# A change to a kernel

A Trainium2 kernel in Tile. Each change is traced through the code before it is run; then its result is given, and at the end why.

## The inputs

The reference program's inputs, by name, type and shape:

~~~text
L0_attn_x: float32 [4, 512, 1024]
L0_ffn_W_base: float32 [1024, 1024]
L0_ffn_b_base: float32 [1024]
L0_ffn_W_gate: float32 [8, 1024]
L0_ffn_A: float32 [8, 16, 1024]
L0_ffn_B: float32 [8, 1024, 16]
L1_attn_wq_a: float32 [256, 1024]
L1_attn_q_a_ln_w: float32 [256]
L1_attn_wq_b: float32 [4096, 256]
L1_attn_wkv_a: float32 [128, 1024]
L1_attn_kv_a_ln_w: float32 [64]
L1_attn_wkv_b: float32 [6144, 64]
L1_attn_wo: float32 [1024, 4096]
L1_ffn_W: float32 [1024, 1024]
L1_ffn_b: float32 [1024]
L1_ffn_A: float32 [8, 16, 1024]
L1_ffn_B: float32 [8, 1024, 16]
L1_ffn_router_W: float32 [8, 1024]
L1_ffn_router_b: float32 [8]
~~~

## The kernel

This version passes the check below. Parts that the changes do not touch are left out, as marked.

~~~python
import math
from contextlib import ExitStack
import concourse.bass as bass
import concourse.tile as tile
from concourse import mybir
from concourse.masks import make_causal_mask, make_identity
from concourse._compat import with_exitstack
F32 = mybir.dt.float32
FR = mybir.dt.float32r
AF = mybir.ActivationFunctionType
ALU = mybir.AluOpType
AX = mybir.AxisListType
PSUM = bass.MemoryType.PSUM
DRAM = bass.MemoryType.DRAM
P = 128
NB, S, D = 4, 512, 1024
NT = NB * S // P
TPB = S // P
ND = D // P
E, R = 8, 16
ER = E * R
H, NOPE, ROPE, VD, KVR, QR = 32, 64, 64, 128, 64, 256
HG = 8
NG = H // HG
HQ = 4
Q_START, Q_END = 34 + 144 + 1, S - 1
LORA_SCALE = 32 / 16
# ... lines 28 to 34 stand in the diff
KINDS = ("b11", "t1", "t2", "b22", "t3", "b21", "t4")
@with_exitstack
def block_kernel(ctx: ExitStack, tc: tile.TileContext, a: dict, out: bass.AP):
    nc = tc.nc
    V, A, G, T = nc.vector, nc.scalar, nc.gpsimd, nc.tensor
    const = ctx.enter_context(tc.tile_pool(name="const", bufs=1))
    small = ctx.enter_context(tc.tile_pool(name="small", bufs=3))
    dram = ctx.enter_context(tc.tile_pool(name="scratch", bufs=1, space=DRAM))
    xpool = tc.tile_pool(name="xres", bufs=1, side="right")
    xp = xpool.__enter__()
    x = xp.tile([P, NT, D], F32, name="x")
    x_in = a["x"].rearrange("(t p) d -> p t d", p=P)
    for j in range(TPB):
        for n in range(NB):
            t = n * TPB + j
            nc.sync.dma_start(out=x[:, t, :], in_=x_in[:, t, :])
    first = const.tile([P, 1], F32, name="first")
    V.memset(first, 1.0)
    A.activation(first, first, AF.Sqrt)
    epsilons = {}
    for eps in (1e-5, 1e-6):
        epsilons[eps] = const.tile([P, 1], F32, name=f"eps{len(epsilons)}")
        V.memset(epsilons[eps], eps)
    ident = const.tile([P, P], F32, name="ident")
    make_identity(nc, ident)
# ... lines 60 to 71 stand in the diff
        root = small.tile([P, n], F32, name="root")
        rooted[0] = A.activation(root, v, AF.Sqrt, bias=epsilons[eps])
        y = small.tile([P, n], F32, name="y")
        V.reciprocal(y, root)
        t = small.tile([P, n], F32, name="nt")
        V.scalar_tensor_tensor(out=t, in0=y, scalar=-0.5, in1=y, op0=ALU.mult, op1=ALU.mult)
        V.scalar_tensor_tensor(out=t, in0=v, scalar=eps, in1=t, op0=ALU.add, op1=ALU.mult)
        y2 = small.tile([P, n], F32, name=name, bufs=bufs)
        V.scalar_tensor_tensor(out=y2, in0=t, scalar=1.5, in1=y, op0=ALU.add, op1=ALU.mult)
        return y2
    def statistics(xs, tag="", bufs=3, junk=()):
        n = len(xs)
        mv = small.tile([P, n, 2], F32, name=f"mv{tag}", bufs=bufs)
        for k, xt in enumerate(xs):
            if k < len(junk):
                nm = small.tile([P, 1], F32, name="nm")
                A.activation(junk[k], xt, AF.Identity, scale=-1.0 / D, accum_out=nm)
                sq = small.tile([P, 1], F32, name="sq")
                A.activation(junk[k], xt, AF.Square, bias=nm, accum_out=sq)
                V.tensor_scalar(mv[:, k, 0:1], nm, -1.0, None, ALU.mult)
                V.tensor_scalar(mv[:, k, 1:2], sq, 1.0 / D, None, ALU.mult)
                continue
            st = small.tile([P, 2, 6], F32, name="st")
            for c in range(2):
                V.bn_stats(st[:, c, :], xt[:, c * 512 : (c + 1) * 512])
            V.bn_aggr(mv[:, k, :], st)
        return mv, rsqrt(mv[:, :, 1], n, 1e-5, f"rstd{tag}", bufs)
    def statistic(mv, xt, k):
        st = small.tile([P, 2, 6], F32, name="st")
        for c in range(2):
            V.bn_stats(st[:, c, :], xt[:, c * 512 : (c + 1) * 512])
        V.bn_aggr(mv[:, k, :], st)
    def normalise(dst, xt, mv, rstd, k, eng=None):
        return (eng or V).tensor_scalar(dst, xt, mv[:, k, 0:1], rstd[:, k : k + 1], ALU.subtract, ALU.mult)
    def split_psum(hi, lo, src):
        A.copy(hi, src)
        V.tensor_tensor(lo, src, f32(hi), ALU.subtract)
    def matmul3(ps, ah, al, bh, bl, start, stop, **kw):
        T.matmul(ps, lhsT=al, rhs=bh, start=start, stop=False, **kw)
        T.matmul(ps, lhsT=ah, rhs=bl, start=False, stop=False, **kw)
        T.matmul(ps, lhsT=ah, rhs=bh, start=False, stop=stop, **kw)
    def transposed(h, pools, ptp, sums=None):
        hp_, lp_ = pools
        hi = hp_.tile([P, ND, P], FR, name="hTh")
        lo = lp_.tile([P, ND, P], FR, name="hTl")
        for half in range(2):
            pt = ptp.tile([P, 4, P], F32, name="pt")
            for c in range(4):
                ch = half * 4 + c
                T.transpose(pt[:, c, :], h[:, ch * P : (ch + 1) * P], ident)
            part = slice(half * 4, half * 4 + 4)
            split_psum(hi[:, part, :], lo[:, part, :], pt)
            if sums is not None:
                dst, r0, r1 = sums
                V.tensor_reduce(dst[:, part, :], pt[:, :, r0:r1], AX.X, ALU.add)
        return hi, lo
    def broadcast_rows(pool, src, n, name):
        t = pool.tile([P, n], F32, name=name)
        nc.sync.dma_start(out=t, in_=src.partition_broadcast(P))
        return t
    def load_split(pool, stage, src, shape, name, eng=None):
        raw = stage.tile(shape, F32, name="stage")
        nc.sync.dma_start(out=raw, in_=src)
        hi = pool.tile(shape, FR, name=f"{name}_h")
        lo = pool.tile(shape, FR, name=f"{name}_l")
        A.copy(hi, raw)
        split = (eng or V).tensor_tensor(lo, raw, f32(hi), ALU.subtract)
        if eng is G:
            behind_split[0] = split
        return hi, lo
    behind_split = [None]
# ... lines 143 to 148 stand in the diff
        hTAp = aside.enter_context(tc.tile_pool(name="a_hTA", bufs=1))
        WAp = aside.enter_context(tc.tile_pool(name="a_WA", bufs=NQA))
        hTA = hTAp.tile([P, GA, S], F32, name="hTA")
        hTB = hTBp.tile([P, GB, S], F32, name="hTB")
# ... lines 153 to 245 stand in the diff
            with tc.tile_pool(name="b_st", bufs=bufs, side="right") as stage:
                for ch in chunks:
# ... lines 248 to 260 stand in the diff
                if k % 2 and k // 2 < NB:
                    statistic(mv, x[:, k // 2 * TPB, :], k // 2)
            stats0 = {0: (mv, rsqrt(mv[:, :, 1], NB, 1e-5, "rstd", 3))}
            aside.close()
            hp = wpools.enter_context(tc.tile_pool(name="b_h", bufs=2, side="right"))
            w0q = wpools.enter_context(tc.tile_pool(name="b_wB", bufs=1, side="right"))
            load_w0(w0q, range(ND // 2, ND), 3, (G, G))
            early = []
            for n in range(2):
                early.append(hp.tile([P, D], F32, name="h"))
                done = normalise(early[n], x[:, n * TPB, :], *stats0[0], n)
# ... lines 272 to 277 stand in the diff
        po = [pop.tile([P, 512], F32, name="po") for _ in cols[part]]
        for chunks in (range(ND),) if not in_halves else (range(ND // 2), range(ND // 2, ND)):
            for ps, (c0, c1) in zip(po, cols[part]):
                for ch in chunks:
                    wh, wl = w[ch]
                    matmul3(ps[:, 0 : c1 - c0], hh[:, ch, :], hl[:, ch, :], wh[:, c0:c1],
                            wl[:, c0:c1], start=(ch == 0), stop=(ch == ND - 1),
                            skip_group_check=in_halves)
        return po
    def weigh(po, rw, ptp, wk):
        hw = wk.tile([P, E, R], F32, name="hw")
        V.tensor_tensor(hw, po[0][:, 0:ER].rearrange("p (e r) -> p e r", e=E),
                        rw.unsqueeze(2).to_broadcast([P, E, R]), ALU.mult)
        pt = ptp.tile([P, 4, P], F32, name="pt")
        T.transpose(pt[:, 0, :], hw.rearrange("p e r -> p (e r)"), ident)
        hwh = wk.tile([P, P], FR, name="hwh")
        hwl = wk.tile([P, P], FR, name="hwl")
        split_psum(hwh, hwl, pt[:, 0, :])
        return hwh, hwl
    def finish(xt, po, hw, cols, bt, to=None):
        at = 0
        first = cols[-1][1] - D
        for s, (c0, c1) in enumerate(cols):
            skip = first if s == 0 else 0
            n = c1 - c0 - skip
            matmul3(po[s][:, skip : c1 - c0], hw[0], hw[1], bt[0][:, at : at + n],
                    bt[1][:, at : at + n], start=False, stop=True, skip_group_check=True)
            done = V.tensor_tensor(xt[:, at : at + n], xt[:, at : at + n],
                                   po[s][:, skip : c1 - c0], ALU.add)
            if to is not None:
                nc.sync.dma_start(out=to[:, at : at + n], in_=xt[:, at : at + n])
            at += n
        return done
    LAST = slice(2, 3)
    order = [n * TPB + j for j in range(TPB) for n in range(NB)]
    x_d = [[dram.tile([P, 512], F32, name=f"x_d{t}_{k}") for k in range(2)] for t in range(NT)]
    rawp = ctx.enter_context(tc.tile_pool(name="raw", bufs=1))
    NA = QR + KVR + ROPE
    wA = []
    def split_shared(pool, ch):
        r = rawA[:, ch * NA : (ch + 1) * NA]
        h, l = (pool.tile([P, NA], FR, name=f"wA{ch}{k}") for k in "hl")
        A.copy(h, r)
        G.tensor_tensor(l, r, f32(h), ALU.subtract)
        wA.append((h, l))
    whole = [(kind, s) for kind in KINDS for s in range(2)
             if kind[0] == "b" and (s or kind == "b11")]
    w1_d = {(kind, s): dram.tile([P, 2 - ((kind, s) in whole), ND // 2, W1B], F32,
                                 name=f"w1_{kind}{s}") for kind in KINDS for s in range(2)}
    def fetch_w1(room, u):
        c, s = divmod(u, 2)
        for k in range(2):
            nc.sync.dma_start(out=room[:, 2 * k * W1B : 2 * (k + 1) * W1B],
                              in_=a["w1"][c + k * ND // 2][:, 2 * s * W1B : 2 * (s + 1) * W1B])
    def prepare_w1(room, u):
        c, s = divmod(u, 2)
        b11, b12, b21, b22 = (room[:, k * W1B : (k + 1) * W1B] for k in range(4))
        for kind, to, a0, a1 in (("t1", b11, b12, b11), ("b22", b22, None, None),
# ... lines 336 to 339 left out
            if a0 is not None:
                V.tensor_tensor(to, a0, a1, ALU.subtract)
            n = 4 + 2 * (len(kept) % 3)
            kept.append((kind, s, c))
            h, l = (room[:, (n + k) * W1B : (n + k + 1) * W1B].bitcast(FR) for k in range(2))
            A.copy(h, to)
            G.tensor_tensor(l, to, f32(h), ALU.subtract)
# ... lines 347 to 355 left out
    stats1, hts1, c1 = {}, {}, ExitStack()
    order1 = order[:1] + [1, 2] + [t for t in order[1:] if t not in (1, 2, 3)]
    order1.insert(6, 3)
    def turn1(s, ptp):
        h = hp1.tile([P, D], F32, name="h")
        n, j = divmod(order1[s], TPB)
        normalise(h, x[:, order1[s], :], *stats1[j], n)
        return transposed(h, (hTh1, hTl1), ptp)
    with tc.tile_pool(name="b_hTh", bufs=2) as hTh, \
            tc.tile_pool(name="b_hTl", bufs=2) as hTl, tc.tile_pool(name="b_w", bufs=1) as bwp, \
            tc.tile_pool(name="b_work", bufs=2) as wk, \
            tc.tile_pool(name="b_pt", bufs=2, space=PSUM) as ptp, \
            tc.tile_pool(name="b_po", bufs=6, space=PSUM) as pop:
        with tc.tile_pool(name="b_stB", bufs=1) as stage:
            b0h, b0l = load_split(bwp, stage, a["b0T"], [P, D], "b0", G)
        bias0 = broadcast_rows(bwp, a["b0"], D, "bias0")
        def route(lg):
            def best(values):
                m = small.tile([P, 1], F32, name="best")
                V.tensor_reduce(m, values, AX.X, ALU.max)
                eq = wk.tile([P, E], F32, name="eq")
                V.scalar_tensor_tensor(out=eq, in0=values, scalar=m, in1=rank,
                                       op0=ALU.is_equal, op1=ALU.mult)
                k = small.tile([P, 1], F32, name="key")
                V.tensor_reduce(k, eq, AX.X, ALU.max)
                one = wk.tile([P, E], F32, name="one")
# ... lines 382 to 384 left out
            rest = wk.tile([P, E], F32, name="rest")
            V.scalar_tensor_tensor(out=rest, in0=one1, scalar=NEG, in1=lg, op0=ALU.mult, op1=ALU.add)
            m2, one2 = best(rest)
            e2 = small.tile([P, 1], F32, name="e2")
            V.tensor_tensor(e2, m2, m1, ALU.subtract)
            A.activation(e2, e2, AF.Exp)
            w1 = small.tile([P, 1], F32, name="w1")
            V.tensor_scalar(w1, e2, 1.0, None, ALU.add)
            V.reciprocal(w1, w1)
            w2 = small.tile([P, 1], F32, name="w2")
            V.tensor_tensor(w2, e2, w1, ALU.mult)
            rw = wk.tile([P, E], F32, name="rw")
            V.tensor_scalar(rw, one1, w1, None, ALU.mult)
            V.scalar_tensor_tensor(out=rw, in0=one2, scalar=w2, in1=rw, op0=ALU.mult, op1=ALU.add)
            return rw
        def routed(po):
            lg = wk.tile([P, E], F32, name="lg")
            V.tensor_copy(lg, po[0][:, ER : ER + E])
            return route(lg)
        def turn0(s):
# ... lines 405 to 407 left out
            else:
                h = hp.tile([P, D], F32, name="h")
                normalise(h, x[:, t, :], *stats0[s // NB], s % NB)
            return transposed(h, (hTh, hTl), ptp)
        hts = {0: turn0(0), 1: turn0(1)}
        po = {0: base(hts[0], w0, W0_COLS, pop, slice(0, 3), True)}
# ... lines 414 to 416 left out
        for s, t in enumerate(order):
            if s + 1 < NT:
                po[s + 1] = base(hts[s + 1], w0, W0_COLS, pop, slice(0, 1))
            q, k = divmod(s, NB)
            hw = weigh(po[s], routed(po[s]), ptp, wk) if s + 1 < NT else hw_last
            if s + 1 < NT:
                po[s + 1] += base(hts[s + 1], w0, W0_COLS, pop, slice(1, 2))
            for i in range(NB):
# ... lines 425 to 427 left out
                if 1 <= Q < TPB:
                    if i == 0:
                        mvs0[Q] = small.tile([P, NB, 2], F32, name="mv", bufs=3)
                    with tc.issue_after(done.ins):
                        statistic(mvs0[Q], x[:, i * TPB + Q, :], i)
                    if i == NB - 1:
                        stats0[Q] = mvs0[Q], rsqrt(mvs0[Q][:, :, 1], NB, 1e-5, "rstd", 3)
            if s + 2 < NT:
                hts[s + 2] = turn0(s + 2)
            if s == NT - 1:
                hts1[1] = turn1(1, ptp)
            with tc.issue_after(behind_split[0].ins):
                G.tensor_tensor(x[:, t, :], x[:, t, :], bias0, ALU.add)
            if s == NT - 2:
                hw_last = weigh(po[s + 1], routed(po[s + 1]), ptp, wk)
            if s + 1 < NT:
                po[s + 1] += base(hts[s + 1], w0, W0_COLS, pop, LAST)
            if s == NT - 2:
                wpools.close()
                hTh1 = c1.enter_context(tc.tile_pool(name="c1_hTh", bufs=2, side="right"))
                hTl1 = c1.enter_context(tc.tile_pool(name="c1_hTl", bufs=2, side="right"))
                hp1 = c1.enter_context(tc.tile_pool(name="c1_h", bufs=2, side="right"))
                hts1[0] = turn1(0, ptp)
# ... lines 451 to 453 left out
            if s in (10, 11, 12, 13):
                kind, half = whole[s - 10]
                row, col = int(kind[1]) - 1, int(kind[2]) - 1
                at = (2 * half + col) * W1B
                with tc.issue_after(kept_x.ins):
                    nc.sync.dma_start(out=w1_d[kind, half][:, 0],
# ... lines 460 to 480 left out
    slots = [ctx.enter_context(tc.tile_pool(name="slots", bufs=1))] * 2
# ... lines 482 to 489 left out
    G.memset(causal, 0.0)
    make_causal_mask(nc, causal[:, S - P : S], -NEG)
    def fetch_query(qd):
        hs = slice(qd * HQ, (qd + 1) * HQ)
# ... lines 494 to 500 left out
        G.memset(wk_, 0.0)
        for c in range(2):
            nc.sync.dma_start(out=pe[:, c], in_=a["wqpT"][:, c, hs, :])
        for k in range(2):
            rows = slice(k * NOPE, (k + 1) * NOPE)
            pair = slice(qd * HQ + k, (qd + 1) * HQ, 2)
            nc.sync.dma_start(out=wqn[rows], in_=a["wqn"][:, pair, :])
            nc.sync.dma_start(out=wk_[rows, :, k * KVR : (k + 1) * KVR], in_=a["wk"][:, pair, :])
        return pe, wqn, wk_
    def prepare_query(fetched, psp, name="po"):
# ... lines 511 to 514 left out
        G.tensor_tensor(wl[:, :, :, NOPE:P], pe, f32(wh[:, :, :, NOPE:P]), ALU.subtract)
        ps = psp.tile([P, 2, HQ, KVR], F32, name=name)
        for c in range(2):
            for i in range(0, HQ, 2):
                T.matmul(ps[:, c, i : i + 2, :], lhsT=wqn[:, i // 2, c * P : (c + 1) * P],
                         rhs=wk_[:, i // 2, :], start=True, stop=True)
        split_psum(wh[:, :, :, 0:NOPE], wl[:, :, :, 0:NOPE], ps)
# ... lines 522 to 537 left out
    NU = len(units)
    queries, probs, pTs, contexts, wouts = {}, {}, {}, {}, {}
    lo_, hi_, mid = slice(NOPE, NOPE + 32), slice(NOPE + 32, P), slice(NOPE, P)
    def query(u, psp, name):
# ... lines 542 to 544 left out
        ps = psp.tile([P, S], F32, name=name)
        for c in range(2):
            matmul3(ps, wh[:, c, i % HQ, :], wl[:, c, i % HQ, :], q[:, 0, c, :], q[:, 1, c, :],
                    start=(c == 0), stop=(c == 1))
        queries[u] = ps
    def rotate_query(u):
        ps = queries[u]
        f = qp.tile([P, S], F32, name="qf")
        A.copy(f, ps)
        t2 = qp.tile([P, S], F32, name="t2", bufs=1)
        V.tensor_tensor(t2[lo_], ps[hi_], ropeT[hi_, 1, :], ALU.mult)
        V.tensor_tensor(t2[hi_], ps[lo_], ropeT[lo_, 1, :], ALU.mult)
        G.tensor_tensor(f[mid], f[mid], ropeT[mid, 0, :], ALU.mult)
        G.tensor_tensor(f[mid], f[mid], t2[mid], ALU.add)
        queries[u] = f
    def split_query(u):
# ... lines 561 to 564 left out
        G.tensor_tensor(l, f[:, P:S], f32(h), ALU.subtract)
        queries[u] = f, h, l
    wqs, batches = {}, {}
    with tc.tile_pool(name="c1_w", bufs=1, side="right") as wap, \
            tc.tile_pool(name="c1_work", bufs=2) as wk, \
            tc.tile_pool(name="c1_pt", bufs=2, space=PSUM) as ptp, \
            tc.tile_pool(name="c1_pq", bufs=3, space=PSUM) as pqp, \
            tc.tile_pool(name="c1_pn", bufs=2, space=PSUM) as pnp, \
            tc.tile_pool(name="c1_pw", bufs=1, space=PSUM) as pwp:
        for ch in range(1, ND):
            split_shared(wap, ch)
        qlnw = wk.tile([P, 2], F32, name="qlnw", bufs=1)
        nc.sync.dma_start(out=qlnw, in_=a["q_ln"].rearrange("(c p) -> p c", p=P))
        V.tensor_scalar(qlnw, qlnw, -SM_SCALE, None, ALU.mult)
        kvlnw = wk.tile([P, KVR], F32, name="kvlnw", bufs=1)
        nc.sync.dma_start(out=kvlnw, in_=a["kv_ln"].partition_broadcast(P))
        ropeN = wk.tile([P, 2, TPB, ROPE], F32, name="ropeN", bufs=1)
        nc.sync.dma_start(out=ropeN, in_=a["ropeN"])
        def project(s, hts):
# ... lines 584 to 590 left out
            junk = wk.tile([P, QR], F32, name="junk")
            A.activation(junk, pq[:, 0:QR], AF.Square, scale=QR ** -0.5, accum_out=ss[:, 0:1])
            A.activation(junk[:, 0:KVR], pq[:, QR : QR + KVR], AF.Square, scale=KVR ** -0.5,
                         accum_out=ss[:, 1:2])
            rs = rsqrt(ss, 2, 1e-6)
            qn = wk.tile([P, QR], F32, name="qn")
            kf = wk.tile([P, P], F32, name="kf")
            A.mul(qn, pq[:, 0:QR], rs[:, 0:1])
            V.scalar_tensor_tensor(out=kf[:, 0:KVR], in0=pq[:, QR : QR + KVR],
                                   scalar=rs[:, 1:2], in1=kvlnw, op0=ALU.mult, op1=ALU.mult)
            pe = QR + KVR
            half = ROPE // 2
            t1 = wk.tile([P, ROPE], F32, name="kt1")
            V.tensor_tensor(t1, pq[:, pe : pe + ROPE], ropeN[:, 0, j, :], ALU.mult)
            t2 = wk.tile([P, ROPE], F32, name="kt2")
            V.tensor_tensor(t2[:, 0:half], pq[:, pe + half : pe + ROPE],
                            ropeN[:, 1, j, 0:half], ALU.mult)
            V.tensor_tensor(t2[:, half:ROPE], pq[:, pe : pe + half],
                            ropeN[:, 1, j, half:ROPE], ALU.mult)
            V.tensor_tensor(kf[:, KVR:P], t1, t2, ALU.add)
            return qn, kf
        def keep(s, qk):
            qn, kf = qk
            b, j = divmod(order1[s], TPB)
            at = slice(j * P, (j + 1) * P)
            nc.sync.dma_start(out=k_d[b][:, j, :], in_=kf[:, 0:KVR])
            pn = pnp.tile([P, 3, P], F32, name="pn")
            for c in range(2):
                T.transpose(pn[:, c, :], qn[:, c * P : (c + 1) * P], ident)
            T.transpose(pn[:, 2, :], kf, ident)
            qT = wk.tile([P, 2, 2, P], FR, name="qT")
            for c in range(2):
                w = qlnw[:, c : c + 1]
                A.mul(qT[:, 0, c, :], pn[:, c, :], w)
                V.scalar_tensor_tensor(out=qT[:, 1, c, :], in0=pn[:, c, :], scalar=w,
                                       in1=f32(qT[:, 0, c, :]), op0=ALU.mult, op1=ALU.subtract)
            nc.sync.dma_start(out=q_d[b][:, :, :, at], in_=f32(qT))
            kT = wk.tile([P, 2, P], FR, name="kT")
            split_psum(kT[:, 0, :], kT[:, 1, :], pn[:, 2, :])
            nc.sync.dma_start(out=kT_d[b][:, :, at], in_=f32(kT))
            if j == 0:
                kF = wk.tile([P, P], F32, name="kF")
# ... lines 633 to 635 left out
        stats1[TPB - 1] = statistics([x[:, t, :] for t in order[-NB:]], "c", 4)
        for s in range(NT + 1):
            if s < NT:
                qk[s] = project(s, hts[s])
            if s + 2 < NT:
                hts[s + 2] = turn1(s + 2, ptp)
# ... lines 642 to 654 left out
    c1.close()
    xpool.__exit__(None, None, None)
    slots.append(ctx.enter_context(tc.tile_pool(name="slotC", bufs=1, side="right")))
    with ExitStack() as c2:
        wup = c2.enter_context(tc.tile_pool(name="c2_wout", bufs=1, side="right"))
        cxp = c2.enter_context(tc.tile_pool(name="c2_cx", bufs=2, side="right"))
        xsp = c2.enter_context(tc.tile_pool(name="c2_x", bufs=5, side="right"))
        pso = c2.enter_context(tc.tile_pool(name="c2_pso", bufs=1, space=PSUM, side="right"))
# ... lines 663 to 666 left out
        rdd = heads.enter_context(tc.tile_pool(name="c2_rdd", bufs=4, space=DRAM))
        psq = heads.enter_context(tc.tile_pool(name="c2_psq", bufs=1, space=PSUM))
        pss = heads.enter_context(tc.tile_pool(name="c2_pss", bufs=2, space=PSUM))
        pst = heads.enter_context(tc.tile_pool(name="c2_pst", bufs=2, space=PSUM))
        psv = heads.enter_context(tc.tile_pool(name="c2_psv", bufs=1, space=PSUM))
        OF = {3: 0, 2: 512, 1: 896, 0: 1152}
# ... lines 673 to 675 left out
        for t in turned_in:
            G.memset(t, 0.0)
        divided = {}
        def divisors(u, rs2):
# ... lines 680 to 684 left out
            for k in range(P // 32):
                at = slice(k * 32, (k + 1) * 32)
# ... lines 687 to 693 left out
        def scores(u):
# ... lines 695 to 703 left out
            for i in range(TPB - 1, -1, -1):
                n = (i + 1) * P
                ps = pss.tile([P, S], F32, name="pss")
                if i == 0:
                    T.matmul(ps[:, 0:n], lhsT=f[:, 0:P], rhs=kF, start=True, stop=True)
                else:
                    at = slice((i - 1) * P, i * P)
                    matmul3(ps[:, 0:n], h[:, at], l[:, at], kT[:, 0, 0:n], kT[:, 1, 0:n],
                            start=True, stop=True)
                to = p[:, OF[i] : OF[i] + n]
                turn_of[0] = V.tensor_tensor_reduce(out=to, in0=ps[:, 0:n], in1=causal[:, S - n : S], scale=1.0,
                                                    scalar=-NEG, op0=ALU.add, op1=ALU.min,
                                                    accum_out=mn[:, i : i + 1])
                A.activation(to, to, AF.Exp, bias=mn[:, i : i + 1], scale=-1.0,
# ... lines 718 to 725 left out
        def turn(u):
            p = probs.pop(u)
            pTs[u] = pT = tp.tile([P, 1280], F32, name="pT")
            for copy, js in ((A.copy, (0,)), (A.copy, (3, 1)), (V.tensor_copy, (2,))):
                ps = pst.tile([P, S], F32, name="pst")
                w = 0
                for j in js:
                    for i in range(j, TPB):
                        T.transpose(ps[:, w : w + P], p[:, OF[i] + j * P : OF[i] + (j + 1) * P], ident)
                        w += P
                copy(pT[:, AT[js[0]] : AT[js[0]] + w], ps[:, 0:w])
                yield
        def context(u):
# ... lines 739 to 742 left out
            ps = psv.tile([P, S], F32, name="psv")
            for j in range(TPB):
                w = S - j * P
                for n in range(2):
                    T.matmul(ps[n * KVR : (n + 1) * KVR, S - w : S], lhsT=k[:, j, :],
                             rhs=pTs[u + n][:, AT[j] : AT[j] + w], start=(j == 0),
                             stop=(j == TPB - 1))
            V.tensor_tensor(contexts[g, b][:, i // 2, :], ps, divided.pop(u), ALU.mult)
            del pTs[u], pTs[u + 1]
            yield
        def operands(parts, add, split):
            for part in parts:
                a11 = part(0, 0)
                yield split(a11)
                a12, a21, a22 = part(0, 1), part(1, 0), part(1, 1)
                s1 = add("s1", a21, a22, ALU.add)
                yield split(s1)
                s2 = add("s2", s1, a11, ALU.subtract)
                yield split(s2)
                s4 = add("s4", a12, s2, ALU.subtract)
                yield split(s4)
                yield split(add("s1", a11, a21, ALU.subtract))
                yield split(a12)
                yield split(a22)
        def adder(pool, width):
            def add(name, a0, a1, op):
# ... lines 769 to 771 left out
            return add
        def splitter(pool, width, name):
            def split(src):
                h = pool.tile([P, width, P], FR, name=f"{name}h", bufs=3)
                l = pool.tile([P, width, P], FR, name=f"{name}l", bufs=3)
                A.copy(h, src)
                G.tensor_tensor(l, src, f32(h), ALU.subtract)
# ... lines 779 to 786 left out
        def project(g, b):
# ... lines 788 to 791 left out
            for j in range(0, TPB, 2):
                at, xs, banks = {}, {}, {}
                for t, k in ((0, 0), (1, 1), (0, 1), (1, 0)):
                    at[t, k] = x_d[b * TPB + j + t][k]
                    xs[t, k] = xsp.tile([P, 512], F32, name="xs")
                    nc.sync.dma_start(out=xs[t, k], in_=at[t, k])
                for kind, bank, start, to, last in STEPS:
# ... lines 799 to 802 left out
                    with tc.issue_after(turn_of[0].ins):
                        if (more := next(outs, None)) is not None:
                            parts.append(more)
                    for c, (wh, wl) in enumerate(w[kind]):
                        matmul3(banks[bank], h[:, c, :], l[:, c, :], wh, wl,
                                start=start and c == 0, stop=c == HG // 4 - 1,
                                skip_group_check=True)
                        if c + 1 < HG // 4:
                            yield
                    turn_of[0] = V.tensor_tensor(xs[to], xs[to], banks[bank], ALU.add)
                    if last and (g, b) == (NG - 1, 0):
                        V.bn_stats(stats_d[j + to[0]][:, to[1], :], xs[to])
                    if last:
                        nc.sync.dma_start(out=at[to], in_=xs[to])
                    yield
        def fetch_output(g, pr):
            room = slot(2)
            wo = [room[:, k * D : (k + 1) * D] for k in range(2)]
            for k in range(2):
                nc.sync.dma_start(out=wo[k], in_=a["woT"][g * HG + 2 * pr + k])
            wv = room[:, 2 * D : 2 * D + 2 * KVR].rearrange("p (k d) -> p k d", k=2)
            nc.sync.dma_start(out=wv, in_=a["wv"][:, g * HG + 2 * pr : g * HG + 2 * pr + 2, :])
            return wo, wv
        def prepare_output(g, fetched):
# ... lines 827 to 830 left out
            def block(n, half, at):
# ... lines 832 to 834 left out
                for k in range(2):
                    T.matmul(po[at][k * KVR : (k + 1) * KVR, :], lhsT=wv[:, k, :],
                             rhs=wo[k][:, half * 512 : half * 512 + 512], start=True, stop=True)
                if half and n + 1 < len(prs):
                    fetched = fetch_output(g, prs[n + 1])
            def src(at):
                return po[at] if at in po else room[:, at, :]
            def kept(to, at):
                A.copy(room[:, to, :], po[at])
            def high(kind, at):
                n = len(wouts[g].setdefault(kind, []))
                h, l = (wup.tile([P, 512], FR, name=f"{kind}{n}{k}") for k in "hl")
                A.copy(h, src(at))
                wouts[g][kind].append((h, l))
            def low(kind, at):
                h, l = wouts[g][kind][-1]
                with tc.issue_after(turn_of[0].ins):
                    V.tensor_tensor(l, src(at), f32(h), ALU.subtract)
            def less(to, a0, a1):
                with tc.issue_after(turn_of[0].ins):
                    V.tensor_tensor(src(to), src(a0), src(a1), ALU.subtract)
# ... lines 856 to 949 left out
        def split_w1(kind, s, cs, eng):
            w = w1[kind, s]
            for c in cs:
                A.copy(w[:, 0, c], f32(w)[:, 1, c])
                eng.tensor_tensor(w[:, 1, c], f32(w)[:, 1, c], f32(w)[:, 0, c], ALU.subtract)
# ... lines 955 to 960 left out
        for u in range(NU + 3):
# ... lines 962 to 970 left out
            sc = scores(u) if u < NU else iter(())
            tn = turn(u - 1) if 0 < u <= NU else iter(())
            if u >= 3 and u % 2:
                cx = context(u - 3)
            advance(sc)
            advance(sc)
# ... lines 977 to 980 left out
            advance(sc)
            advance(sc)
# ... lines 983 to 997 left out
            if u < NU:
# ... lines 999 to 1006 left out
                if (g, b) == (NG - 1, NB - 1) and i == 1:
                    late = raw()
                    hs = {0: [late[:, (t + 1) * D : (t + 2) * D] for t in range(2)]}
                    load_x(0, hs[0])
                    nc.sync.dma_start(out=late[:, 0:D], in_=a["b1T"])
                if (g, b) == (NG - 1, NB - 1) and i in (4, 5):
                    load_w1("t" + "12"[i - 4], 0, (0, 2)[i - 4])
        heads.close()
        attn.close()
        advance(filler, 3)
        dp = ctx.enter_context(ExitStack())
        dp.enter_context(tc.manual_schedule(engines={e.engine for e in (T, V, A, G)}))
        w1p += [dp.enter_context(tc.tile_pool(name="d_w0", bufs=1))]
        abp = dp.enter_context(tc.tile_pool(name="d_a", bufs=1))
        splits = dp.enter_context(tc.tile_pool(name="d_split", bufs=3))
        ptp = dp.enter_context(tc.tile_pool(name="d_pt", bufs=2, space=PSUM))
        NP = NT // 2
        blocks, sums, roots, offs = {}, {}, {}, {}
        def fetch_h(q):
            hs[q] = [hp.tile([P, D], F32, name=f"h{t}") for t in range(2)]
            load_x(q, hs[q])
        def fetch_x(q, ts=range(2)):
            if 0 in ts:
                xo[q] = [xop.tile([P, D], F32, name=f"xo{t}") if q % 2 else
                         late[:, (t + 1) * D : (t + 2) * D] for t in range(2)]
            load_x(q, xo[q], ts)
        def root(mv, n):
            r = small.tile([P, n], F32, name="root")
            A.activation(r, mv[:, :, 1], AF.Sqrt, bias=epsilons[1e-5])
            return mv, r
        def scales(mv, r, n, tiles):
            v = mv[:, :, 1]
# ... lines 1039 to 1041 left out
            V.scalar_tensor_tensor(out=t, in0=y, scalar=-0.5, in1=y, op0=ALU.mult, op1=ALU.mult)
            V.scalar_tensor_tensor(out=t, in0=v, scalar=1e-5, in1=t, op0=ALU.add, op1=ALU.mult)
            y2 = small.tile([P, n], F32, name="y2d")
            V.scalar_tensor_tensor(out=y2, in0=t, scalar=1.5, in1=y, op0=ALU.add, op1=ALU.mult)
            off = small.tile([P, n], F32, name="off")
            V.scalar_tensor_tensor(out=off, in0=mv[:, :, 0], scalar=-1.0, in1=y2, op0=ALU.mult,
                                   op1=ALU.mult)
            for k, s in enumerate(tiles):
# ... lines 1050 to 1054 left out
        def turn1(q, half):
            for t in range(2):
                j = (2 * q + t) % TPB
                pt = ptp.tile([P, 4, P], F32, name="pt")
                for c in range(4):
                    ch = half * 4 + c
                    T.transpose(pt[:, c, :], hs[q][t][:, ch * P : (ch + 1) * P], ident)
                blocks[t, half] = abp.tile([P, ND // 2, P], F32, name=f"a{t}{half}")
                A.copy(blocks[t, half], pt)
                r0, r1 = max(Q_START - j * P, 0), min(Q_END - j * P, P)
                if r0 < r1:
                    if half == 0:
                        sums[j] = small.tile([P, ND, 1], F32, name=f"sum{j}")
                    V.tensor_reduce(sums[j][:, half * 4 : half * 4 + 4, :], pt[:, :, r0:r1], AX.X,
                                    ALU.add)
        def pair_sums(k):
            name, a0, a1, op = (("s1", (1, 0), (1, 1), ALU.add), ("s2", "s1", (0, 0), ALU.subtract),
                                ("s4", (0, 1), "s2", ALU.subtract),
                                ("s3", (0, 0), (1, 0), ALU.subtract))[k]
# ... lines 1074 to 1086 left out
        at, xs, banks = {}, {}, {}
        def fetch_last(j):
            for t, k in ((0, 0), (1, 1), (0, 1), (1, 0)):
                at[j + t, k] = x_d[(NB - 1) * TPB + j + t][k]
                xs[j + t, k] = xsp.tile([P, 512], F32, name="xs")
                nc.sync.dma_start(out=xs[j + t, k], in_=at[j + t, k])
        fetch_last(0)
        load_w1("b11", 0)
        mv = small.tile([P, TPB, 2], F32, name="mv")
        for s in range(TPB):
            V.bn_aggr(mv[:, s, :], stats_d[s])
        for n in range(14):
# ... lines 1099 to 1101 left out
            if n < 12:
                queue.append(next(outs))
            if start:
                banks[bank] = pso.tile([P, 512], F32, name=f"po{bank}")
            for c, (wh, wl) in enumerate(w[kind]):
                matmul3(banks[bank], h[:, c, :], l[:, c, :], wh, wl, start=start and c == 0,
                        stop=c == HG // 4 - 1, skip_group_check=True)
            if n == 0:
                mv, r = root(mv, TPB)
            to = xs[j + t, k]
# ... lines 1112 to 1138 left out
    hp = dp.enter_context(tc.tile_pool(name="d_h", bufs=1))
    w1r = dp.enter_context(tc.tile_pool(name="d_c", bufs=1, side="right"))
    xop = dp.enter_context(tc.tile_pool(name="d_x", bufs=1, side="right"))
    wk = dp.enter_context(tc.tile_pool(name="d_work", bufs=2, side="right"))
    acc = dp.enter_context(tc.tile_pool(name="d_acc", bufs=1, space=PSUM))
    lop = dp.enter_context(tc.tile_pool(name="d_lo", bufs=2, space=PSUM))
# ... lines 1145 to 1157 left out
    def mixture(sums):
# ... lines 1159 to 1162 left out
        part = wk.tile([P, E, ND], F32, name="part")
# ... lines 1164 to 1167 left out
        pr = ptp.tile([P, 4, P], F32, name="pt")
# ... lines 1169 to 1173 left out
        V.tensor_reduce(nmx, lg, AX.X, ALU.max, negate=True)
        ex = small.tile([P, E], F32, name="ex1")
        den = small.tile([P, 1], F32, name="den1")
        A.activation(ex, lg, AF.Exp, bias=nmx, accum_out=den)
        yield
        rden = small.tile([P, 1], F32, name="rden1")
# ... lines 1180 to 1185 left out
    def lora(q, t):
        for k in range(2):
            at = slice(k * 512, (k + 1) * 512)
            ps = lop.tile([P, 512], F32, name="lo")
# ... lines 1190 to 1193 left out
    def weighed(q, t):
# ... lines 1195 to 1198 left out
        pt = ptp.tile([P, 4, P], F32, name="pt")
# ... lines 1200 to 1209 left out
        at = slice(k * D // 4, (k + 1) * D // 4)
        G.tensor_tensor(xo[q][t][:, at], xo[q][t][:, at], bias1[:, at], ALU.add)
    def product(q, step, s, h, l):
        kind, bank, start, (t, half), _ = STEPS[step]
# ... lines 1214 to 1216 left out
        ps, w = banks[s, bank], w1[kind, s]
# ... lines 1218 to 1221 left out
        at = (2 * s + half) * W1B - (ER if s or half else 0)
        if (s, half) == (0, 1):
            at, skip = W1B, ER
            to = inputs[q][:, t, :]
# ... lines 1226 to 1229 left out
        to = xo[q][t][:, at : at + W1B - skip]
        V.tensor_tensor(to, to, ps[:, skip:W1B], ALU.add)
    def last_out(q, s):
        at = slice(0, 2 * W1B - ER) if s == 0 else slice(2 * W1B - ER, D)
# ... lines 1234 to 1246 left out
    mix, at_work = None, {}
# ... lines 1248 to 1250 left out
    for q in range(NP):
# ... lines 1252 to 1255 left out
        for step in range(7):
# ... lines 1257 to 1279 left out
            if more and q + 1 >= TPB // 2:
                if step == 1:
                    mv = small.tile([P, 2, 2], F32, name="mvd")
# ... lines 1283 to 1287 left out
                if step == 2:
                    mv, r = root(mv, 2)
# ... lines 1290 to 1331 left out
            if not odd and step == 6:
                mix = mixture(sums)
# ... lines 1334 to 1354 left out
def _laid_out(i):
    import numpy as np
    even_odd = np.concatenate([np.arange(0, ROPE, 2), np.arange(1, ROPE, 2)])
    half = ROPE // 2
# ... lines 1359 to 1405 left out
~~~

## The check

Each version is built for the chip and then run in the instruction-level simulator with its race detector on. The run must end, and the outputs must be finite and agree with the reference within bounds. A version can fail by a data race, a semaphore race, a deadlock, NaN or inf, wrong values, a read of memory that it has not written, or a refusal by the build. The simulator fills memory that was never written with NaN and refuses most reads of bytes that still belong to an earlier tile. Tile gives a tile its slot at its first write; tiles of one tag take their slots in the order in which the code first writes them, while other ready work may be reordered; a deadlock over slots is found when the kernel is built.

## Change 1, to the kernel above

~~~diff
--- before.py
+++ after.py
@@ -28,7 +28,7 @@
 MSCALE = 0.1 * 1.0 * math.log(128.0) + 1.0
 SM_SCALE = (NOPE + ROPE) ** (-0.5) * MSCALE * MSCALE
 NEG = -1.0e30
-GW = 32
+GW, GL = 32, 16
 NGR = D // GW
 W0_COLS = ((0, 392), (392, 776), (776, 1160))
 W1B = (ER + D) // 4
@@ -60,12 +60,14 @@
     rank = const.tile([P, E], F32, name="rank")
     for e in range(E):
         G.memset(rank[:, e : e + 1], float(E - e))
-    same_col = const.tile([P, GW], F32, name="same_col")
-    V.tensor_copy(same_col, ident[:, 0:GW])
-    for n in range(1, NB):
-        V.tensor_tensor(same_col, same_col, ident[:, n * GW : (n + 1) * GW], ALU.add)
+    same_col = const.tile([P, GL], F32, name="same_col")
+    V.tensor_reduce(same_col, ident.rearrange("p (k l) -> p l k", l=GL), AX.X, ALU.add)
+    same_half = const.tile([P, 2], F32, name="same_half")
+    V.tensor_reduce(same_half, ident.rearrange("p (b k) -> p b k", b=2), AX.X, ALU.add)
     same_n = const.tile([P, NB], F32, name="same_n")
-    V.tensor_reduce(same_n, ident.rearrange("p (n l) -> p n l", n=NB), AX.X, ALU.add)
+    each_n = const.tile([P, 2 * NB], F32, name="each_n")
+    V.tensor_reduce(each_n, ident.rearrange("p (k l) -> p k l", l=GL), AX.X, ALU.add)
+    V.tensor_reduce(same_n, each_n.rearrange("p (b n) -> p n b", b=2), AX.X, ALU.add)
     def f32(t):
         return t.bitcast(F32)
     def rsqrt(v, n, eps, name="y2", bufs=3):
@@ -143,6 +145,7 @@
     rooted = [None]
     GA, GB = 20, 12
     NQA, NQ = GA // 4, NGR // 4
+    GBK = 8
     wpools, aside = ExitStack(), ExitStack()
     with tc.tile_pool(name="a_hTB", bufs=1) as hTBp, tc.tile_pool(name="a_WB", bufs=GB // 4) as WBp, \
             tc.tile_pool(name="a_work", bufs=2) as wk:
@@ -153,93 +156,102 @@
         def hT(g):
             return hTA[:, g, :] if g < GA else hTB[:, g - GA, :]
         exps = []
-        def weights(gram, eng):
-            masked = wk.tile([P, 4 * NB, GW], F32, name="masked")
-            V.tensor_tensor(masked, gram.rearrange("p g (n l) -> p (g n) l", n=NB),
-                            same_col.unsqueeze(1).to_broadcast([P, 4 * NB, GW]), ALU.mult)
-            sc = wk.tile([P, 4, NB], F32, name="sc")
+        def weights(gram):
+            n = GBK * NB
+            masked = wk.tile([P, n, GL], F32, name="masked")
+            V.tensor_tensor(masked, gram.rearrange("p g (m l) -> p (g m) l", m=NB),
+                            same_col.unsqueeze(1).to_broadcast([P, n, GL]), ALU.mult)
+            sc = wk.tile([P, GBK, NB], F32, name="sc")
             V.tensor_reduce(sc.rearrange("p g n -> p (g n)"), masked, AX.X, ALU.add)
-            top = small.tile([P, 4, 1], F32, name="top")
+            top = small.tile([P, GBK, 1], F32, name="top")
             V.tensor_reduce(top, sc, AX.X, ALU.max)
-            ex = wk.tile([P, 4, NB], F32, name="ex")
-            V.tensor_tensor(ex, sc, top.to_broadcast([P, 4, NB]), ALU.subtract)
+            ex = wk.tile([P, GBK, NB], F32, name="ex")
+            V.tensor_tensor(ex, sc, top.to_broadcast([P, GBK, NB]), ALU.subtract)
             exps.append(A.activation(ex, ex, AF.Exp, scale=1.0 / math.sqrt(S)))
-            den = small.tile([P, 4, 1], F32, name="den")
+            den = small.tile([P, GBK, 1], F32, name="den")
             V.tensor_reduce(den, ex, AX.X, ALU.add)
-            rden = small.tile([P, 4, 1], F32, name="rden")
+            rden = small.tile([P, GBK, 1], F32, name="rden")
             V.reciprocal(rden, den)
-            pr = wk.tile([P, 4, NB], F32, name="pr")
-            V.tensor_tensor(pr, ex, rden.to_broadcast([P, 4, NB]), ALU.mult)
-            V.tensor_tensor(pr, pr, same_n.unsqueeze(1).to_broadcast([P, 4, NB]), ALU.add)
-            wt = wk.tile([P, 4 * NB, GW], F32, name="wt", bufs=3)
+            pr = wk.tile([P, GBK, NB], F32, name="pr")
+            V.tensor_tensor(pr, ex, rden.to_broadcast([P, GBK, NB]), ALU.mult)
+            V.tensor_tensor(pr, pr, same_n.unsqueeze(1).to_broadcast([P, GBK, NB]), ALU.add)
+            halves = wk.tile([P, GBK, 2, NB], F32, name="halves")
+            V.tensor_tensor(halves, pr.unsqueeze(2).to_broadcast([P, GBK, 2, NB]),
+                            same_half.unsqueeze(1).unsqueeze(3).to_broadcast([P, GBK, 2, NB]),
+                            ALU.mult)
+            return halves
+        def turned(halves, k, psp, Wp, eng):
+            wt = wk.tile([P, 8 * NB, GL], F32, name="wt", bufs=3)
             eng.tensor_tensor(
-                wt, pr.rearrange("p g n -> p (g n)").unsqueeze(2).to_broadcast([P, 4 * NB, GW]),
-                same_col.unsqueeze(1).to_broadcast([P, 4 * NB, GW]), ALU.mult)
-            return wt.rearrange("p (g n) l -> p g (n l)", g=4)
-        def turned(wt, ps, Wp):
+                wt, halves[:, 4 * k : 4 * k + 4].rearrange("p g b m -> p (g b m)").unsqueeze(2)
+                .to_broadcast([P, 8 * NB, GL]),
+                same_col.unsqueeze(1).to_broadcast([P, 8 * NB, GL]), ALU.mult)
+            wt = wt.rearrange("p (g k) l -> p g (k l)", g=4)
+            ps = psp.tile([P, 4, P], F32, name="ps")
             for g in range(4):
                 T.transpose(ps[:, g, :], wt[:, g, :], ident)
             w = Wp.tile([P, 4, P], F32, name="w")
             A.copy(w, ps)
             return w
-        xv = x.rearrange("p (n j) (g l) -> p j g n l", n=NB, l=GW)
+        xv = x.rearrange("p (n j) (k l) -> p j k n l", n=NB, l=GL)
         def mix(q, w, j, psp):
             ps = psp.tile([P, 4, P], F32, name="ps")
             for g in range(4):
                 T.matmul(ps[:, g, :], lhsT=hT(4 * q + g)[:, j * P : (j + 1) * P], rhs=w[:, g, :],
                          start=True, stop=True)
-            xs = xv[:, j, 4 * q : 4 * q + 4]
-            V.tensor_tensor(xs, xs, ps.rearrange("p g (n l) -> p g n l", n=NB), ALU.add)
+            xs = xv[:, j, 8 * q : 8 * q + 8]
+            V.tensor_tensor(xs, xs, ps.rearrange("p g c -> p (g c)")
+                            .rearrange("p (k n l) -> p k n l", n=NB, l=GL), ALU.add)
         psA, psB = ExitStack(), ExitStack()
-        with tc.tile_pool(name="a_hB", bufs=1) as hBp, tc.tile_pool(name="a_hA", bufs=2) as hAp:
-            gAp = psA.enter_context(tc.tile_pool(name="a_gA", bufs=1, space=PSUM))
-            hB = [hBp.tile([P, GB, P], F32, name=f"hB{j}") for j in range(TPB)]
-            junk = hBp.tile([P, D], F32, name="junk")
-            gA = [gAp.tile([P, 4, P], F32, name=f"gA{q}") for q in range(NQA)]
-            with tc.tile_pool(name="a_pt", bufs=NQ - NQA, space=PSUM, side="right") as ptp:
+        with tc.tile_pool(name="a_h", bufs=2) as hp, tc.tile_pool(name="a_junk", bufs=1) as junkp:
+            junk = junkp.tile([P, D], F32, name="junk")
+            gp = psA.enter_context(tc.tile_pool(name="a_g", bufs=1, space=PSUM))
+            grams = [gp.tile([P, GBK, 2 * GW], F32, name=f"g{k}") for k in range(NGR // GBK)]
+            with tc.tile_pool(name="a_pt", bufs=4, space=PSUM, side="right") as ptp:
                 for j in range(TPB):
-                    hA = hAp.tile([P, GA, P], F32, name="hA")
+                    h = hp.tile([P, NGR, P], F32, name="h")
                     xs = [x[:, n * TPB + j, :] for n in range(NB)]
                     sets = (xs[:3], xs[3:]) if j == 0 else (xs,)
                     norms = []
                     with tc.issue_after((normed if j == 1 else rooted[0]).ins) if j else ExitStack():
                         for k, part in enumerate(sets):
-                            mv, rstd = statistics(part, "", 3,
-                                                  [junk] * (k == 0) * (1 + (j > 1)))
+                            mv, rstd = statistics(part, "", 3, [junk] * (k == 0) * (1 + (j > 1)))
                             norms += [(mv, rstd, i) for i in range(len(part))]
                             if j == 0 and k == 0:
                                 off = small.tile([P, 3], F32, name="off")
                                 V.scalar_tensor_tensor(out=off, in0=mv[:, :, 0], scalar=-1.0,
                                                        in1=rstd, op0=ALU.mult, op1=ALU.mult)
-                    for dst, c0, c1 in ((hA, 0, GA * GW), (hB[j], GA * GW, D)):
+                    hv = h.rearrange("p g c -> p (g c)").rearrange("p (k n l) -> p n k l", n=NB, l=GL)
+                    for c in range(0, D, 512) if j == 0 else (0,):
+                        at = slice(c, c + (512 if j == 0 else D))
                         for n, (mv, rstd, i) in enumerate(norms):
-                            to = dst.rearrange("p g (n l) -> p n g l", n=NB)[:, n]
-                            xt = xs[n][:, c0:c1].rearrange("p (g l) -> p g l", l=GW)
-                            if j == 0 and c0 == 0 and n < 3:
+                            to = hv[:, n, at.start // GL : at.stop // GL]
+                            xt = xs[n][:, at].rearrange("p (k l) -> p k l", l=GL)
+                            if j == 0 and n < (2 if c else 3):
                                 normed = A.activation(to, xt, AF.Identity, bias=off[:, i : i + 1],
                                                       scale=rstd[:, i : i + 1])
                             else:
-                                normalise(to, xt, mv, rstd, i, G if c0 and n < 2 else V)
-                    for q in range(NQ):
+                                normalise(to, xt, mv, rstd, i)
+                    def turn(q):
                         pt = ptp.tile([P, 4, P], F32, name="pt")
                         for g in range(4 * q, 4 * q + 4):
-                            src = hA[:, g, :] if g < GA else hB[j][:, g - GA, :]
-                            T.transpose(pt[:, g % 4, :], src, ident)
+                            T.transpose(pt[:, g % 4, :], h[:, g, :], ident)
                         dst = hTA[:, 4 * q : 4 * q + 4] if q < NQA else hTB[:, 4 * q - GA : 4 * q - GA + 4]
                         A.copy(dst[:, :, j * P : (j + 1) * P], pt)
-                    for g in range(GA):
-                        T.matmul(gA[g // 4][:, g % 4, :], lhsT=hA[:, g, :], rhs=hA[:, g, :],
-                                 start=(j == 0 and g % 4 == 0), stop=(j == TPB - 1),
-                                 skip_group_check=True)
-            gBp = psB.enter_context(tc.tile_pool(name="a_gB", bufs=1, space=PSUM, side="right"))
-            gB = [gBp.tile([P, 4, P], F32, name=f"gB{q}") for q in range(NQ - NQA)]
-            for q in range(NQ - NQA):
-                for g in range(4):
-                    for j in range(TPB):
-                        T.matmul(gB[q][:, g, :], lhsT=hB[j][:, 4 * q + g, :],
-                                 rhs=hB[j][:, 4 * q + g, :], start=(j == 0 and g == 0),
-                                 stop=(j == TPB - 1), skip_group_check=True)
-            ws = [turned(weights(g, (G, V)[q % 2]), g, WAp) for q, g in enumerate(gA)]
+                    def gram(q):
+                        for g in range(4 * q, 4 * q + 4):
+                            for b in range(2):
+                                half = slice(b * 2 * GW, (b + 1) * 2 * GW)
+                                T.matmul(grams[g // GBK][half, g % GBK, :], lhsT=h[:, g, half],
+                                         rhs=h[:, g, half], start=(j == 0 and g % GBK == 0),
+                                         stop=(j == TPB - 1), skip_group_check=True)
+                    for q in range(NQ):
+                        if j < TPB - 1:
+                            turn(q)
+                        gram(q)
+                    if j == TPB - 1:
+                        for q in range(NQ):
+                            turn(q)
         w0p = wpools.enter_context(tc.tile_pool(name="b_wA", bufs=1, side="right"))
         w0 = []
         def load_w0(pool, chunks, bufs, engines):
@@ -248,13 +260,18 @@
                     w0.append(load_split(pool, stage, a["w0"][ch], [P, W0_COLS[-1][1]], f"w0{ch}",
                                          engines[ch % 2]))
         load_w0(w0p, range(ND // 2), 2, (G, G))
-        psA.close()
         with tc.tile_pool(name="a_ps", bufs=4, space=PSUM) as psp:
-            ws += [turned(weights(g, (V, G)[q % 2]), g, WBp) for q, g in enumerate(gB)]
+            ws = []
+            for k, gram in enumerate(grams):
+                halves = weights(gram)
+                for i in range(2):
+                    q = 2 * k + i
+                    ws.append(turned(halves, i, psp, WAp if q < NQA else WBp, (V, G)[i]))
+                    if q > 0:
+                        mix(q - 1, ws[q - 1], 0, psp)
+            mix(NQ - 1, ws[NQ - 1], 0, psp)
             with tc.issue_after(exps[-1].ins):
                 A.activation(first, first, AF.Sqrt)
-            for q in range(NQ):
-                mix(q, ws[q], 0, psp)
             mv = small.tile([P, NB, 2], F32, name="mv", bufs=3)
             for k, (q, j) in enumerate((q, j) for q in range(NQA) for j in range(1, TPB)):
                 mix(q, ws[q], j, psp)
@@ -272,6 +289,7 @@
             for j in range(1, TPB):
                 for q in range(NQA, NQ):
                     mix(q, ws[q], j, psp)
+        psA.close()
         psB.close()
     def base(hts, w, cols, pop, part, in_halves=False):
         hh, hl = hts
~~~

### Trace

1. The diff, hunk by hunk.
- Constants: `GL = 16` joins `GW = 32`.
- Masks: `same_col` becomes `[P, 16]`, built by one `tensor_reduce`. New are `same_half` `[P, 2]` and `each_n` `[P, 8]`; `same_n` `[P, 4]` is now reduced from `each_n`.
- `GBK = 8`.
- `weights` works on 8 groups and returns `halves` `[P, 8, 2, 4]`. `turned` builds `wt` `[P, 32, 16]` and allocates its own `ps`. `mix` views x as 16-wide blocks.
- Pools: `a_hB`/`a_hA` become `a_h` (bufs 2) and `a_junk`. Four gram banks replace `gA`/`gB`, and `a_pt` takes bufs 4.
- Gram matmuls become 64x64, in two partition halves.
- `psA.close()` moves behind the `a_ps` block. Weights and the first `mix` calls are interleaved there.

2. New layout. `h.rearrange(...)("p (k n l) -> p n k l", n=NB, l=GL)` puts feature block k, batch n, lane l at column 64k + 16n + l. A 128-column group g holds k = 2g and k = 2g+1. For a row p of a group's gram, b = p // 64, n = (p % 64) // 16, l = p % 16. The mask therefore needs `same_col[p, l'] = 1` exactly when p % 16 = l', which is sixteen columns per partition.

3. `same_half`: `ident.rearrange("p (b k) -> p b k", b=2)` is `[128, 2, 64]`. Reducing the innermost 64 leaves `[128, 2]`, with a 1 at b = p // 64. The output tile is `[P, 2]`, so counts and meaning agree.

4. `each_n`: `ident.rearrange("p (k l) -> p k l", l=GL)` is `[128, 8, 16]`. Reducing `AX.X` leaves 8 values per partition, with a 1 at p // 16. The tile is `[P, 2 * NB] = [P, 8]`, so they agree. Then `"p (b n) -> p n b", b=2` is `[128, 4, 2]` and reduces to `[128, 4]`, with a 1 at (p // 16) % 4. That is the batch of step 2, so `same_n` is right.

5. `same_col`: the tile is `const.tile([P, GL], ...)`, 16 values per partition. Its source is `ident.rearrange("p (k l) -> p k l", l=GL)`, the very view of step 4. Does the reduction leave 16 values? `AX.X` is the innermost free axis. The kernel's other uses confirm it: `top` `[P, 8, 1]` comes from `sc` `[P, 8, 4]`, and the old `same_n` `[P, 4]` came from `[P, 4, 32]`. Here the innermost axis is l with count 16, and the kept axis is k with count 8. The result has 8 values against an output of 16. The view needed by step 2 would keep l and reduce k, namely `[128, 16, 8]`. The printed string does not do that.

6. Consequence of step 5. The instruction takes 8 x 16 = 128 elements, reduced to 8 per partition, while its output pattern names 16. The Trainium skill's page on DVE scalar operands, raw-bit mode and write accounting says that the number written must match the destination pattern exactly, and that a mismatch hangs the NEFF. This is thus an ill-formed instruction, not merely a wrong mask. A builder that compares output and reduced input shapes stops at it, before anything runs. The builder's own check is not printed. Without one, only columns 0..7 could be filled, with ones at p // 16 instead of p % 16. Columns 8..15 would then stay unwritten and be read by the `masked` multiply. No path gives a correct mask.

7. PSUM space. `grams` has 32 // 8 = 4 tiles of 8 x 64 x 4 = 2048 bytes, four banks. `a_pt` has 4 banks of 4 x 128 x 4 = 2048 bytes, which makes 8. After `a_pt` closes, `a_ps` takes 4 while the grams stay, again 8. `psA.close()` comes outside the `a_ps` block, so stack order holds. This closes.

8. Accumulation flags. At j = 0, g = 0, b = 0, `start` is true and the output covers partitions 0..63 of bank g0. At b = 1 it is true again, on partitions 64..127. The Trainium skill's PSUM page gives the clear as the bank times the quadrants written, so the second clear touches only quadrants 2 and 3. Groups g = 1..7 at j = 0 find clear bits and overwrite; j = 1..3 accumulate; the next bank starts at g = 8. On the last trip, j = 3, g = 31, the output is `grams[3][half, 7, :]`. Output starts of 0 and 64 are legal column positions, and every matmul has K = 128, so there are no differing row tiles. This closes.

9. `h` lifetime and coverage. At j = 0 the two 512-feature chunks give k slices 0:32 and 32:64, i.e. g 0..15 and 16..31, and all four `norms` are walked in each. At j = 1..3 one chunk covers k 0:64. The last trip runs all `gram(q)` and then all `turn(q)`. Both read `h` of the same trip, so two slots suffice. `junk` is written by activations only. This closes.

10. `weights`, `turned` and `mix` shapes. `gram` `[P, 8, 64]` with m = 4 gives `[P, 32, 16]`, matching `masked`. `halves[:, 4k:4k+4]` flattens to 4 x 2 x 4 = 32, matching `8 * NB`. `wt` regroups to 4 x 128. `xv[:, j, 8q : 8q + 8]` has 8 x 4 x 16 = 512 elements, matching `ps`. For q = 7, `mix(NQ - 1, ...)` follows the loop, so every q gets j = 0 once. These lines fit a 16-wide `same_col`, which only confirms the tile width in step 5.

11. SBUF. The `a_h` phase uses 2 x 16384 + 4096 = 36864 bytes, against 24576 + 4096 + 20480 = 49152 before. `wk` grows by 3 x 2 x 64 + 2 x 256 = 896 bytes. With x 65536, hTA and hTB 65536, the w pools 16384 and `wk` about 11520, the phase with `w0` halves (37120) and staging (9280) totals 205376. That is below the earlier peak of 158080 + 49152 = 207232. No shortage appears.

12. Weighing. The rest of the redesign closes. The `same_col` reduction is certain on every schedule and sits near the start of the kernel. Its output has 16 elements where the reduction leaves 8. The likeliest first failure is a refusal by the builder's shape check. If that check is absent, the next candidate is the read of unwritten columns of `same_col`, with NaN or wrong values behind it.

Verdict before the run: the build refuses it (chance of passing: 4 in 100).

### Result

The version passed the check.

## Why change 1 passed

A near version was refused by the build:

~~~text
ValueError: Not enough space for pool "b_st" with 9.0625 kb per partition, max_allocated=0 in MemoryType.SB. There was 7.875 kb per partition left
  Pool allocated at kernel.py:259
  line 1422, in kernel: block_kernel(tc, args, out)
~~~

From that version to this one:

~~~diff
--- before.py
+++ after.py
@@ -204,6 +204,5 @@
                             .rearrange("p (k n l) -> p k n l", n=NB, l=GL), ALU.add)
         psA, psB = ExitStack(), ExitStack()
-        with tc.tile_pool(name="a_h", bufs=2) as hp:
-            junkp = psB.enter_context(tc.tile_pool(name="a_junk", bufs=1, side="right"))
+        with tc.tile_pool(name="a_h", bufs=2) as hp, tc.tile_pool(name="a_junk", bufs=1) as junkp:
             junk = junkp.tile([P, D], F32, name="junk")
             gp = psA.enter_context(tc.tile_pool(name="a_g", bufs=1, space=PSUM))
~~~

The place where the near version ran out is SBUF, when `load_w0(w0p, range(ND // 2), 2, (G, G))` opens `b_st` with `bufs=2`. Each buffer is 1160 x 4 = 4640 bytes, so the pool needs 9280 bytes, the message's 9.0625 kb. The line that keeps room is `with tc.tile_pool(name="a_h", bufs=2) as hp, tc.tile_pool(name="a_junk", bufs=1) as junkp:`. It ends `a_junk` with `a_h`, before `b_wA` and `b_st` are opened.

The near version entered `a_junk` in `psB` with `side="right"`. `psB.close()` comes only after all the mixing, so `junk`, 1024 x 4 = 4096 bytes, was still held while `w0` loaded. The message left 7.875 kb. Returning 4 kb gives 11.875 kb, so 9.0625 kb fits with 2.8125 kb over. That sum follows from the message and the code; the version that passed shows that the pool fits, but prints no figure for the room left.

The rule is from the message and code: a pool holds its space until its context closes, and a new pool must fit in what is left. The new masks also hold: `same_col` needs sixteen sums per partition and gets them from a view that keeps l and reduces k. PSUM stays at eight banks, four of `grams` and four of `a_pt` or `a_ps`.

On a chip. No chip run of this version is shown, and a pass in the simulator leaves that open.

The trace in hindsight. Step 5 went wrong. It took the source of `same_col` for "the very view of step 4", but the view of `same_col` is `"p (k l) -> p l k"`, and of the masks only `each_n` reduces `"p (k l) -> p k l"`. Reducing k leaves 16 values, with a one at l = p % 16, just what step 2 requires. Comparing the two pattern strings letter by letter would have shown it.

Step 6 built a count mismatch, unwritten columns and a refusal on that misreading; none exists in this version, and the cited write-count rule is not touched. Step 12 repeats it.

Step 11 reached the right answer. Its 205376 and 207232 recount, but it never named that `junk` must be gone before `b_st`, the one pool lifetime that the near version shows to be decisive.

To carry over. When a change moves a scratch tile into another pool or exit stack, check which later pools open before that stack closes and add the tile's bytes to their sum. Before resting a certain fault on a rearranged view, compare its pattern string with its neighbour's letter by letter.
